# A change to a kernel

A Trainium2 kernel in raw Bass. Each change is traced through the code before it is run; then its result is given, and at the end why.

## The inputs

From the reference program:

~~~python
kernel_name = 'mk_gnn_resnorm_d2_gnn_r8_81a827'
~~~

The reference program's inputs, by name, type and shape:

~~~text
x: float32 [6250, 128]
src: int32 [100000]
dst: int32 [100000]
edge_attr_128: float32 [100000, 128]
edge_type_100: int32 [100000]
L0_gnn_fc_w: float32 [512, 128]
L0_gnn_attn: float32 [100, 4, 128]
L1_gnn_W: float32 [128, 128]
L1_gnn_b: float32 [128]
L1_gnn_a1_w: float32 [128]
L1_gnn_a1_b: float32 [1]
L1_gnn_a2_w: float32 [128]
L1_gnn_a2_b: float32 [1]
~~~

## The kernel

This version passes the check below. Parts that the changes do not touch are left out, as marked.

~~~python
from contextlib import ExitStack
import concourse.bass as bass
from concourse import mybir
ALU = mybir.AluOpType
ACT = mybir.ActivationFunctionType
AX = mybir.AxisListType
F32 = mybir.dt.float32
BF16 = mybir.dt.bfloat16
I32 = mybir.dt.int32
U16 = mybir.dt.uint16
F16 = mybir.dt.float16
P = 128
N = 6250
E = 100000
NP = P * -(-N // P)
BN = 122
BMUL, BSHIFT = 2149, 18
NS = -(-N // BN)
NX = NS * BN
NLAST = N - (NS - 1) * BN
PMAIN = 112
CHUNKS = [(q, min(q + 8, NS)) for q in range(0, NS, 8)]
EARLY = 32
RUNS = [(0, EARLY)] + [c for c in CHUNKS if c[0] >= EARLY]
BY_DVE = [q for q in range(NS) if (q % 4 == 3 if q < EARLY else q % 2 == 1)]
BY_ACT = [q for q in range(NS) if q not in BY_DVE]
HC = 4
HCHUNKS = NS // HC
TG = 4
GE = TG * P
G0 = 4 * -(-E // (4 * GE))
EP = G0 * GE
T0 = G0 * TG
HALF = T0 // 2
G1 = 8 * -(-(G0 + NS) // 8)
G1_LEAST = 8 * -(-G0 // 8)
T1 = G1 * TG
W = 64
NREL, NH = 100, 4
D4 = NH * P
SLOTS = 4
S1 = 8
LAG = 5
AHEAD = 5
D1 = 4
HROW = P + 2
HX = P + 3
OROW = P + 1
BIG = 1.0e30
SLOPE0, SLOPE1, EPS = 0.2, 0.01, 1e-5
J = 32
PARTS3 = 3
RSLOTS = 4
RLAG = 3
CH = -(-T1 // P)
TS = CH * P * P
TRASH = 2 * TS
MAX_PASSES = max(-(-NP // W), GE // J)
PASS_IN = 16 * TG * G0 // SLOTS
PASS_SC = 16 * G0 // SLOTS
PAIR_BITS = 10
def build(nc, x, x_t, e, src_pg, dst_pg, dst_g, rel_g, fcT, attn, WT, Wn, b, a1, a1b, a2, a2b, out):
    with ExitStack() as ctx:
        def sb(name, shape, dt=F32):
            return ctx.enter_context(nc.sbuf_tensor(name, shape, dt))
        def sem(name):
            return ctx.enter_context(nc.semaphore(name))
        def sems(name, n):
            return [sem(f"{name}{i}") for i in range(n)]
        base_dram = nc.dram_tensor("base_dram", (2, G0), I32).ap()
        table = nc.dram_tensor("sorted_edges", (TRASH + NS * J, 1), F32).ap()
        h_dram = nc.dram_tensor("h_rows", (NX, HROW), F32).ap()
        loc_dram = nc.dram_tensor("sorted_sources", (TS // GE, GE), BF16).ap()
# ... lines 74 to 128 left out
        arena = sb("arena", [P, NS * T0 // 2])
# ... lines 130 to 132 left out
        o_all = arena[:, h_end:o_end]
        o_sb = arena[0:BN, h_end:o_end].rearrange("p (b k) -> p b k", b=NS + 1)
        xn = arena[0:BN, o_end:o_end + NS * P].rearrange("p (b k) -> p b k", b=NS)
        accT = sb("accT", [P, max(NP + W, NX)])
# ... lines 137 to 144 left out
        room = sb("room", [P, e_end + 2 * TG * P])
# ... lines 146 to 166 left out
        top = sb("top", [P, 2])
        top_old = sb("top_old", [P, 2])
        dm = sb("dm", [P, SLOTS])
        decay = sb("decay", [P, SLOTS])
        el = sb("el", [P, 2, TG])
        ed = sb("ed", [P, 2, TG])
        pr = sb("pr", [P, 2, TG])
# ... lines 174 to 181 left out
        tab_sum = e_sb[:, :, :, :].rearrange("p s u k -> p (s u k)")[:, 0:CH * P]
        src_i, dst_i = [w_flat[:, j * T0:(j + 1) * T0].bitcast(I32) for j in range(2)]
        mT = accT[:, 0:SLOTS * GE // 2].bitcast(BF16).rearrange("p (s k) -> p s k", s=SLOTS)
        pen = accT[:, S1 * GE // 2:S1 * GE // 2 + SLOTS * GE].rearrange("p (s k) -> p s k", s=SLOTS)
        hg_all = room[:, 0:S1 * TG * HROW].rearrange("p (s u k) -> p s u k", s=S1, u=TG)
        hg = [hg_all[:, k, :, :] for k in range(S1)]
        z_flat = z[:, 0, :, :].rearrange("p a k -> p (a k)")
        y_flat = y[:, 0, :, :].rearrange("p a k -> p (a k)")
        y_high = y[:, 1, :, :].rearrange("p a k -> p (a k)")
# ... lines 191 to 203 left out
        both = z_flat[:, 0:CH * P].bitcast(I32)
        msg_flat = msg[:, :, :, :].rearrange("p s u k -> p (s u k)")
        blk_f, live = [msg_flat[:, j * G1:(j + 1) * G1] for j in range(2)]
        ge = msg_flat[0:NS, 2 * G1:3 * G1]
        s1_parts = msg_flat[:, TG * HROW:TG * HROW + 2 * G1].bitcast(BF16)[:, 0:G1 * PARTS3].rearrange(
            "p (g c) -> p g c", c=PARTS3)
        before = accT[0:NS, 2 * GE:2 * GE + T0]
        before_v = before.rearrange("b (g u) -> b g u", u=TG)
# ... lines 212 to 221 left out
        FP = [ctx.enter_context(nc.psum_tensor(f"FP{i}", [P, 2, 512], F32)) for i in range(2)]
        WP = [ctx.enter_context(nc.psum_tensor(f"WP{i}", [P, 512], F32)) for i in range(2)]
        def turned(q):
            return FP[q // HC % 2][0:BN, 0, q % HC * P:(q % HC + 1) * P]
        def h_raw(q):
            bank = (FP[q // HC % 2][0:BN, 1, :], WP[q // HC % 2][0:BN, :])[q % HC // 2]
            return bank[:, q % 2 * HX:(q % 2 + 1) * HX]
        EPS_T = ctx.enter_context(nc.psum_tensor("EP", [P, 512], F32))
        AP_ = ctx.enter_context(nc.psum_tensor("AP", [P, 512], F32))
        def rows_of(k):
            return FP[k % 2][:, 0, :]
        def back_of(k):
            return (EPS_T[:, 0:2 * TG * PARTS3], FP[0][:, 1, 0:2 * TG * PARTS3])[k % 2]
        def sums_of(k):
            return (AP_[:, 0:OROW], FP[1][:, 1, 0:OROW])[k % 2]
        s_load = sem("s_load")
        s_src = sem("s_src")
        s_win = sem("s_win")
# ... lines 240 to 328 left out
        n_s1t = sem("n_s1t")
# ... lines 330 to 338 left out
        g_in = sems("g_in", S1)
        i1_ready = sem("i1_ready")
        s1_ready = sem("s1_ready")
# ... lines 342 to 347 left out
        v_done = sem("v_done")
        m_ready = sem("m_ready")
        decay_ready = sem("decay_ready")
        ed_ready = sem("ed_ready")
        pr_ready = sem("pr_ready")
        sm_read = sem("sm_read")
        spots_ready = sem("spots_ready")
        h_scaled = sem("h_scaled")
        step_done = sem("step_done")
        st_ready = sem("st_ready")
# ... lines 358 to 360 left out
        NLOADS = 12
        def pass_count(eng):
            eng.wait_ge(s_passes, 1)
            return eng.value_load(passes[0:1, 0:1], min_val=1, max_val=MAX_PASSES)
        def group_count(eng):
            eng.wait_ge(s_count, 1)
            return eng.value_load(more_groups[0:1, 0:1], min_val=0, max_val=G1 - G1_LEAST)
        def meet(eng, p):
            eng.sem_inc(pass_end, 1)
            eng.wait_ge(pass_go, p + 1)
            eng.sem_inc(meet_turn, 1)
# ... lines 372 to 399 left out
            def group(g, k, lead):
                if not lead:
                    sp.wait_ge(f_done, 2 * (g - SLOTS + 1))
                sp.dma_start(e_sb[:, k % SLOTS, :, :],
                             e[bass.ds(g * P, P), :].rearrange("p (u k) -> p u k", u=TG)).then_inc(e_in[k % SLOTS], 16)
                if k >= 2 or not lead:
                    sp.wait_ge(rel_absd, g - 1)
                sp.dma_start(rel_sb[:, k % 2, :],
                             rel_g[bass.ds(g, 1), :].to_broadcast([NREL, GE])).then_inc(rel_in[k % 2], 16)
# ... lines 409 to 424 left out
            def sources(g, k, lead):
                if not lead:
                    sp.wait_ge(mT_ready, g - RSLOTS + 1)
                sp.dma_start(loc_row[:, k % RSLOTS, :],
                             loc_dram[bass.ds(g, 1), :].to_broadcast([P, GE])).then_inc(loc_in[k % RSLOTS], 16)
# ... lines 430 to 457 left out
        def _(pool):
# ... lines 459 to 461 left out
            def group(g, k, lead):
                pool.wait_ge(pk_ready, g + 1)
                if not lead:
                    pool.wait_ge(x_added, g - SLOTS + 1)
                pool.sem_inc(pool_turn, 1)
                for u in range(TG):
                    pool.indirect_dma_start(xg[:, k, u, 0:P], None, x[:, :], bass.IndirectOffsetOnAxis(
                        ap=pks[:, k, u:u + 1], axis=0)).then_inc(xg_in[k], 16)
            def scatter(g, k, lead):
                pool.wait_ge(r_copied, 2 * g + 2)
                if k:
                    pool.wait_ge(sc_in[k - 1], PASS_SC * p + 16 + (g - k) * 4)
                elif not lead:
                    pool.wait_ge(sc_in[SLOTS - 1], PASS_SC * p + g * 4)
                pool.sem_inc(pool_turn, 1)
                pool.indirect_dma_start(table[:, :], bass.IndirectOffsetOnAxis(ap=ridx[:, k:k + 1], axis=0),
                                        runs[:, k, :], None).then_inc(sc_in[k], 16)
            with pool.Fori(0, pass_count(pool)) as p:
# ... lines 480 to 490 left out
                meet(pool, p)
            pool.memset(o_all, 0.0).then_inc(o_zero, 1)
            for c in range(HCHUNKS):
                pool.wait_ge(n_hb, HC * (c + 1))
                pool.dma_start(h_dram.rearrange("(b p) k -> p b k", p=BN)[PMAIN:BN, HC * c:HC * (c + 1), :],
                               h_sb[PMAIN:BN, HC * c:HC * (c + 1), 0:HROW]).then_inc(h_small, 16)
            pool.wait_ge(h_out, 16 * HCHUNKS)
            pool.wait_ge(h_small, 16 * HCHUNKS)
            def group1(g, k, lead):
                pool.wait_ge(i1_ready, g + 1)
                if not lead:
                    pool.wait_ge(step_done, g - S1 + 5)
                pool.sem_inc(pool_turn, 1)
                for u in range(TG):
                    pool.indirect_dma_start(hg[k][:, u, :], None, h_dram[:, :], bass.IndirectOffsetOnAxis(
                        ap=idx1[:, k, u:u + 1], axis=0)).then_inc(g_in[k], 16)
            more = group_count(pool)
            for k in range(S1):
                group1(k, k, True)
            for g in range(S1, G1_LEAST - S1):
                group1(g, g % S1, False)
# ... lines 512 to 522 left out
        def _(act):
# ... lines 524 to 535 left out
            def numbers(g, k, lead):
                if not lead:
                    act.wait_ge(xg_in[k], PASS_IN * p + 16 * TG + (g - k - SLOTS) * 16)
                nc.scalar.activation(pks[:, k, :], pk[:, bass.ds(g, 1), :].rearrange("p o k -> p (o k)"),
                                     ACT.Copy).then_inc(pk_ready, 1)
            def relation(g, k, lead):
                act.wait_ge(rel_in[k % 2], 16 + (g - k % 2) * 8)
                if not (lead and k == 0):
                    act.wait_ge(rel_ready, g)
                nc.scalar.activation(rel_abs[:, :], rel_sb[:, k % 2, :], ACT.Abs,
                                     bias=neg_col[0:NREL, :]).then_inc(rel_absd, 1)
                act.wait_ge(rel_absd, g + 1)
                if k >= 2 or not lead:
                    act.wait_ge(w_done, TG * (g - 1))
                nc.scalar.activation(rel_oh[:, k % 2, :], rel_abs[:, :], ACT.Relu, bias=1.0,
                                     scale=-1.0).then_inc(rel_ready, 1)
            def copy(g, k, lead, u):
                act.wait_ge(w_done, TG * g + u + 1)
                if u % 2 == 0 and not (lead and 2 * k + u // 2 < 2):
                    act.wait_ge(z_done, 2 * g + u // 2 - 1)
                nc.scalar.activation(w_sb[:, u // 2, u % 2, :], WP[u % 2][:, :], ACT.Copy).then_inc(w_copied, 1)
            def blocks(g, k, lead):
                if k >= 2 or not lead:
                    act.wait_ge(r_done, g - 1)
                for u in range(TG):
                    ins = nc.scalar.activation(boh[:, k % 2, u, :],
                                               onehot[:, :, bass.ds(g * TG + u, 1)].rearrange("p b o -> p (b o)"),
                                               ACT.Identity, bias=0.0, scale=pay[:, bass.ds(g * TG + u, 1)])
                ins.then_inc(boh_ready, 1)
            def compact(g, k, lead):
                act.wait_ge(r_done, g + 1)
                if not lead:
                    act.wait_ge(sc_in[k], PASS_SC * p + 16 + (g - k - SLOTS) * 4)
                nc.scalar.activation(runs[:, k, :], EPS_T[0:NS, 0:J], ACT.Copy).then_inc(r_copied, 1)
                nc.scalar.activation(ridx[:, k:k + 1], spot_i[:, bass.ds(g, 1)], ACT.Copy).then_inc(r_copied, 1)
            def step(g, k, lead, left=SLOTS):
                blocks(g, k, lead)
                copy(g, k, lead, 0)
                copy(g, k, lead, 1)
                if left > 1:
                    relation(g + 1, (k + 1) % SLOTS, lead and k < SLOTS - 1)
                copy(g, k, lead, 2)
                if left > 2:
                    numbers(g + 2, (k + 2) % SLOTS, lead and k < SLOTS - 2)
                copy(g, k, lead, 3)
                compact(g, k, lead)
# ... lines 582 to 596 left out
            for c in range(HCHUNKS + 1):
# ... lines 598 to 606 left out
                if c == HCHUNKS // 2:
                    act.wait_ge(t_turned, 1)
                    nc.scalar.activation(both[:, 0:4 * P], EPS_T[:, :], ACT.Copy)
                    nc.scalar.activation(both[:, 4 * P:CH * P], AP_[:, 0:(CH - 4) * P], ACT.Copy).then_inc(t_cast, 1)
            act.wait_ge(s_dec, 1)
            def idx(g, k, lead):
                if not lead:
                    act.wait_ge(g_in[k], 16 * TG + (g - k - S1) * 8)
                nc.scalar.activation(idx1[:, k, :], sd[:, bass.ds(g * TG, TG)], ACT.Copy).then_inc(i1_ready, 1)
            def block_s1(g, k, lead):
                if not lead:
                    act.wait_ge(step_done, g - S1 + 2)
                nc.scalar.activation(mparts[:, k, 0, :], s1_parts[:, bass.ds(g, 1), :].rearrange("p o c -> p (o c)"),
                                     ACT.Copy).then_inc(s1_ready, 1)
            def penalty(g, k, lead):
                act.wait_ge(mT_ready, g + 1)
                if k >= SLOTS or not lead:
                    act.wait_ge(v_done, g - 3)
                nc.scalar.activation(pen[:, k % SLOTS, :], mT[:, k % SLOTS, :], ACT.Identity, bias=neg_big[:, :],
                                     scale=BIG).then_inc(pen_ready, 1)
            def decays(g, k, lead):
                act.wait_ge(m_ready, g + 1)
                if k >= SLOTS or not lead:
                    act.wait_ge(st_ready, g - 3)
                nc.scalar.activation(decay[:, k % SLOTS:k % SLOTS + 1], dm[:, k % SLOTS:k % SLOTS + 1], ACT.Exp).then_inc(decay_ready, 1)
            def probs(g, k, lead):
                act.wait_ge(ed_ready, g + 1)
                if k >= 2 or not lead:
                    act.wait_ge(h_scaled, TG * (g - 1))
                nc.scalar.activation(pr[:, k % 2, :], ed[:, k % 2, :], ACT.Exp).then_inc(pr_ready, 1)
            def scale(g, k, lead):
                act.wait_ge(pr_ready, g + 1)
                for u in range(TG):
                    nc.scalar.activation(hg[k][:, u, 0:P + 1], hg[k][:, u, 0:P + 1], ACT.Identity, bias=0.0,
                                         scale=pr[:, k % 2, u:u + 1]).then_inc(h_scaled, 1)
            def step1(g, k, lead, ahead=True):
                if ahead:
                    penalty(g + 2, (k + 2) % S1, lead and k < S1 - 2)
                if not (lead and k < 2):
                    probs(g - 2, (k - 2) % S1, lead)
                    scale(g - 2, (k - 2) % S1, lead)
                if not (lead and k == 0):
                    decays(g - 1, (k - 1) % S1, lead)
# ... lines 650 to 689 left out
        def _(pe):
            for q in range(NS):
                pe.wait_ge(s_oh, q + 1)
                for hf in range(2):
                    mm = pe.matmul(WP[hf][0:NS, 0:HALF], sel[:, NS - 1 - q:2 * NS - 1 - q],
                                   onehot[:, q, hf * HALF:(hf + 1) * HALF], start=(q == 0), stop=(q == NS - 1))
            mm.then_inc(s_cnt, 1)
            pe.wait_ge(s_pad, 1)
            pe.matmul(EPS_T[0:NS, 0:1], tri[0:NS, 0:NS], pad_f[:, :], start=True, stop=True).then_inc(s_bb, 1)
# ... lines 699 to 721 left out
            def products(g, k, lead, u):
# ... lines 723 to 735 left out
                for j in range(3):
                    mm = pe.matmul(WP[u % 2][:, :], rel_oh[:, k % 2, u * P:(u + 1) * P], at_p[:, j, :],
                                   start=(j == 0), stop=(j == 2))
                mm.then_inc(w_done, 1)
            def aggregate(g, k, lead):
                pe.wait_ge(x_added, g + 1)
                pe.wait_ge(doh_ready, g + 1)
                if not (lead and k == 0):
                    pe.wait_ge(acc_done, g)
                for u in range(TG):
                    mm = pe.matmul(AP_[:, 0:W], msg[:, k % 2, u, :], doh[:, k % 2, u, :], start=(u == 0),
                                   stop=(u == TG - 1))
                mm.then_inc(agg_done, 1)
            def compact(g, k, lead):
                pe.wait_ge(joh_ready, g + 1)
                pe.wait_ge(boh_ready, g + 1)
                if not (lead and k == 0):
                    pe.wait_ge(r_copied, 2 * g)
                for u in range(TG):
                    mm = pe.matmul(EPS_T[0:NS, 0:J], boh[:, k % 2, u, :], joh[:, k % 2, u, :],
                                   start=(u == 0), stop=(u == TG - 1))
                mm.then_inc(r_done, 1)
            def group(g, k, lead):
                products(g, k, lead, 0)
                products(g, k, lead, 1)
                if not (lead and k < 2):
                    aggregate(g - 2, (k - 2) % SLOTS, lead)
                products(g, k, lead, 2)
                products(g, k, lead, 3)
                compact(g, k, lead)
# ... lines 766 to 775 left out
            for c in range(HCHUNKS):
# ... lines 777 to 779 left out
                for q in blocks:
                    mm = pe.transpose(turned(q), accT[:, q * BN:(q + 1) * BN], ident[:, :])
                mm.then_inc(n_tr, 1)
                if c >= 2:
                    pe.wait_ge(n_hb, HC * (c - 1))
                for q in blocks:
                    mm = pe.matmul(h_raw(q), accT[:, q * BN:(q + 1) * BN], wt_sb[:, :], start=True, stop=True)
                mm.then_inc(n_h, 1)
                if c == HCHUNKS // 2 - 2:
                    pe.wait_ge(t_sum, 1)
                    for u in range(CH):
                        mm = pe.transpose((EPS_T, AP_)[u // 4][:, u % 4 * P:(u % 4 + 1) * P],
                                          tab_sum[:, u * P:(u + 1) * P], ident[:, :])
                    mm.then_inc(t_turned, 1)
            pe.wait_ge(n_hb, NS)
            pe.wait_ge(t_cast, 1)
            pe.transpose(EPS_T[0:NS, 0:BN], h_sb[:, :, HX - 1], ident[0:BN, 0:BN]).then_inc(n_s1t, 1)
            pe.wait_ge(n_s1c, 1)
            pe.matmul(AP_[:, 0:G1], s1t[:, :], bg[:, :], start=True, stop=True).then_inc(n_s1g, 1)
            pe.wait_ge(l1_ready, 1)
            def rows(g, k, lead):
                pe.wait_ge(g_in[k], 16 * TG + (g - k) * 8)
                if k >= 2 or not lead:
                    pe.wait_ge(v_done, g - 1)
                for u in range(TG):
                    mm = pe.matmul(rows_of(k)[:, u * P:(u + 1) * P], hg[k][:, u, P + 1:P + 2].to_broadcast([P, P]),
                                   ident[:, :], start=True, stop=True)
                return mm
            def back(g, k, lead):
                pe.wait_ge(m_ready, g + 1)
                pe.wait_ge(s1_ready, g + 1)
                if k >= 2 or not lead:
                    pe.wait_ge(sm_read, g - 1)
                for u in range(TG):
                    mm = pe.matmul(back_of(k)[:, u * 2 * PARTS3:(u + 1) * 2 * PARTS3], mT[:, k % SLOTS, u * P:(u + 1) * P],
                                   mparts[:, k, :, :].rearrange("p c a -> p (c a)"), start=True, stop=True)
                return mm
            def attend(g, k, lead):
                pe.wait_ge(spots_ready, g + 1)
                pe.wait_ge(h_scaled, TG * (g + 1))
                if k >= 2 or not lead:
                    pe.wait_ge(st_ready, g - 1)
                for u in range(TG):
                    mm = pe.matmul(sums_of(k), spots[k % 4][:, u, :], hg[k][:, u, 0:P + 1],
                                   start=(u == 0), stop=(u == TG - 1))
                return mm
            def step1(g, k, lead, ahead=True):
                if ahead:
                    rows(g + 2, (k + 2) % S1, lead and k < S1 - 2)
                mm = back(g, k, lead)
                if not (lead and k < 3):
                    mm = attend(g - 3, (k - 3) % S1, lead)
                mm.then_inc(step_done, 1)
            more = group_count(pe)
            tail = pe.snap(more + (G1_LEAST - S1))
            rows(0, 0, True)
            rows(1, 1, True).then_inc(step_done, 1)
            for k in range(S1):
                step1(k, k, True)
            for g in range(S1, G1_LEAST - 2 * S1):
                step1(g, g % S1, False)
            with pe.Fori(G1_LEAST - 2 * S1, pe.snap(more + (G1_LEAST - 2 * S1 + 1)), S1) as i:
                for k in range(S1):
                    step1(i + k, k, False)
            for k in range(S1):
                step1(tail + k, k, False, k < S1 - 2)
            for k in range(S1 - 3, S1):
                attend(tail + k, k, False).then_inc(step_done, 1)
        @block.vector
        def _(dve):
            v = nc.vector
            steps = [0]
            def link(ins):
                steps[0] += 1
                ins.then_inc(dve_step, 1)
                dve.wait_ge(dve_step, steps[0])
# ... lines 856 to 975 left out
            def members_of(m):
                if m >= 4:
                    dve.wait_ge(s_picked, m - 3)
                v.tensor_scalar(in_pair[m // 2 % 2], pair_b, float(m), None, ALU.is_equal).then_inc(s_member, 1)
# ... lines 980 to 1002 left out
            def window(g, k, lead):
                if k >= 2 or not lead:
                    dve.wait_ge(agg_done, g - 1)
                v.tensor_tensor(doh[:, k % 2, :, :],
                                iota_row[:, 0:W].rearrange("p (o w) -> p o w", o=1).to_broadcast([P, TG, W]),
                                dloc[:, bass.ds(g * TG, TG)].rearrange("p (u o) -> p u o", o=1)
                                .to_broadcast([P, TG, W]), ALU.is_equal).then_inc(doh_ready, 1)
            def records(g, k, lead):
                if not (lead and k < 2):
                    dve.wait_ge(r_done, g - 1)
                v.tensor_tensor(joh[:, k % 2, :, :], iota_row[:, 0:J].rearrange("p (o w) -> p o w", o=1)
                                .to_broadcast([P, TG, J]),
                                rank[:, bass.ds(g * TG, TG)].rearrange("p (u o) -> p u o", o=1)
                                .to_broadcast([P, TG, J]), ALU.is_equal).then_inc(joh_ready, 1)
            def accumulate(g, k, lead):
                r = dve.value_load(base_rep[0:1, bass.ds(g, 1)], min_val=0, max_val=NP)
                dve.wait_ge(agg_done, g + 1)
                if not (lead and k == 0):
                    dve.wait_ge(acc_done, g)
                v.tensor_tensor(accT[:, bass.ds(r, W)], accT[:, bass.ds(r, W)], AP_[:, 0:W],
                                ALU.add).then_inc(acc_done, 1)
            def weigh_pair(g, k, lead, h):
                dve.wait_ge(f_done, 2 * g + h + 1)
                dve.wait_ge(w_copied, TG * g + 2 * h + 2)
                if not (lead and k == 0):
                    dve.wait_ge(y_done, g)
                v.tensor_tensor(z[:, h, :, :], FP[h][:, :, :], w_sb[:, h, :, :], ALU.mult).then_inc(z_done, 1)
            def slope(g, k, lead):
                dve.wait_ge(z_done, 2 * g + 2)
                if not (lead and k == 0):
                    dve.wait_ge(hs_done, g)
                v.scalar_tensor_tensor(y[:, :, :, :], z[:, :, :, :], SLOPE0, z[:, :, :, :], ALU.mult,
                                       ALU.max).then_inc(y_done, 1)
            def halve(g, k, lead):
                dve.wait_ge(y_done, g + 1)
                if not (lead and k == 0):
                    dve.wait_ge(msg_ready, g)
                v.tensor_tensor(hs[:, :, :], y_all[:, :, 0:D4 // 2], y_all[:, :, D4 // 2:D4],
                                ALU.add).then_inc(hs_done, 1)
            def finish(g, k, lead):
                dve.wait_ge(hs_done, g + 1)
                if not (lead and k < 2):
                    dve.wait_ge(agg_done, g - 1)
                v.tensor_tensor(msg[:, k % 2, :, :], hs[:, :, 0:P], hs[:, :, P:2 * P],
                                ALU.add).then_inc(msg_ready, 1)
            def add_x(g, k, lead):
                dve.wait_ge(msg_ready, g + 1)
                dve.wait_ge(xg_in[k], PASS_IN * p + 16 * TG + (g - k) * 16)
                dve.sem_inc(dve_turn, 1)
                v.tensor_tensor(msg[:, k % 2, :, :], msg[:, k % 2, :, :], xg[:, k, :, 0:P],
                                ALU.add).then_inc(x_added, 1)
# ... lines 1054 to 1093 left out
            def moments(first, end):
                for q in range(first, end):
                    ins = v.bn_stats(stats[:, q, :], xn[:, q, :])
                link(ins)
                for q in range(first, end):
                    ins = v.bn_aggr(mv[:, q, :], stats[:, q, :])
                ins.then_inc(n_var, 1)
            def rates(n, run):
                dve.wait_ge(n_std, n)
                link(v.reciprocal(rstd[:, run], rstd[:, run]))
                v.scalar_tensor_tensor(nmr[:, run], mv[:, run, 0], -1.0, rstd[:, run], ALU.mult,
                                       ALU.mult).then_inc(n_rs, 1)
# ... lines 1106 to 1144 left out
            v.tensor_copy(ssf, ss).then_inc(s_ssf, 1)
            dve.wait_ge(n_s1t, 1)
            v.tensor_copy(s1t[:, 0:BN], EPS_T[0:NS, 0:BN]).then_inc(n_s1c, 1)
            dve.wait_ge(n_s1g, 1)
            v.tensor_copy(WP[0][:, 0:P], iota_row[:, :])
# ... lines 1150 to 1155 left out
            link(v.tensor_tensor(s1_rest, s1_rest, s1_parts[:, :, 1], ALU.subtract))
            v.tensor_copy(s1_parts[:, :, 2], s1_rest).then_inc(l1_ready, 1)
            dve.wait_ge(l1_ready, 1)
            def members(g, k, lead):
                dve.wait_ge(loc_in[k % RSLOTS], 16 + (g - k % RSLOTS) * (16 // RSLOTS))
                v.tensor_tensor(mT[:, k % SLOTS, :], loc_row[:, k % RSLOTS, :], WP[1][:, 0:1].to_broadcast([P, GE]),
                                ALU.is_equal).then_inc(mT_ready, 1)
            def update(g, k, lead):
                r = dve.value_load(blk_i[0:1, bass.ds(g, 1)], min_val=0, max_val=NS * OROW)
                dve.wait_ge(step_done, g + 5)
                dve.wait_ge(decay_ready, g + 1)
                if not (lead and k == 0):
                    dve.wait_ge(st_ready, g)
                v.scalar_tensor_tensor(o_all[:, bass.ds(r, OROW)], o_all[:, bass.ds(r, OROW)], decay[:, k % SLOTS:k % SLOTS + 1],
                                       sums_of(k), ALU.mult, ALU.add).then_inc(st_ready, 1)
            def edge_parts(g, k, lead):
                dve.wait_ge(step_done, g + 2)
                v.tensor_reduce(sm[:, :, :], back_of(k).rearrange("p (u c a) -> p u c a", c=2, a=PARTS3), AX.X,
                                ALU.add).then_inc(sm_read, 1)
            def edge_sum(g, k, lead, at):
                dve.wait_ge(sm_read, g + 1)
                v.tensor_tensor(el[:, 0, :], sm[:, :, 0],
                                hg_all[:, bass.ds(at, 1), :, P + 1].rearrange("p o u -> p (o u)"),
                                ALU.add).then_inc(edge_summed, 1)
            def edge_lrelu(g, k, lead):
                dve.wait_ge(edge_summed, g + 1)
                v.scalar_tensor_tensor(el[:, 1, :], el[:, 0, :], SLOPE1, el[:, 0, :], ALU.mult,
                                       ALU.max).then_inc(edge_sloped, 1)
            def edge_shift(g, k, lead):
                dve.wait_ge(edge_sloped, g + 1)
                if k >= 2 or not lead:
                    dve.wait_ge(pr_ready, g - 1)
                v.tensor_tensor(ed[:, k % 2, :], el[:, 1, :], sm[:, :, 1], ALU.subtract).then_inc(ed_ready, 1)
            def maximum(g, k, lead):
                dve.wait_ge(pen_ready, g + 1)
                dve.wait_ge(step_done, g if not lead or k else 1)
                dve.sem_inc(dve_turn, 1)
                v.tensor_tensor_reduce(junk[:, :], pen[:, k % SLOTS, :], rows_of(k), 1.0, -BIG, ALU.add, ALU.max,
                                       vmax[:, :]).then_inc(v_done, 1)
            def max_old(g, k, lead):
                if k >= 1 or not lead:
                    dve.wait_ge(m_ready, g)
                v.tensor_tensor(top_old[:, :], top[:, :], start_b[:, bass.ds(g, 1)].to_broadcast([P, 2]),
                                ALU.min).then_inc(old_ready, 1)
            def max_raw(g, k, lead):
                dve.wait_ge(v_done, g + 1)
                dve.wait_ge(old_ready, g + 1)
                v.scalar_tensor_tensor(top[:, 0:1], vmax[:, :], s1g[:, bass.ds(g, 1)], top_old[:, 0:1], ALU.add,
                                       ALU.max).then_inc(raw_ready, 1)
            def part(at, j):
                return mparts[:, bass.ds(at, 1), 1, j:j + 1].rearrange("p o a -> p (o a)")
            def max_lrelu(g, k, lead, at):
                dve.wait_ge(raw_ready, g + 1)
                v.scalar_tensor_tensor(top[:, 1:2], top[:, 0:1], SLOPE1, top[:, 0:1], ALU.mult, ALU.max)
                v.scalar_tensor_tensor(part(at, 0), top[:, 0:1], SLOPE1, top[:, 0:1], ALU.mult,
                                       ALU.max).then_inc(top_ready, 1)
            def max_rest(g, k, lead, at):
                dve.wait_ge(top_ready, g + 1)
                if k >= SLOTS or not lead:
                    dve.wait_ge(decay_ready, g - 3)
                v.tensor_tensor(rest[:, :], top[:, 1:2], part(at, 0), ALU.subtract)
                v.tensor_tensor(part(at, 1), top[:, 1:2], part(at, 0), ALU.subtract)
                v.tensor_tensor(dm[:, k % SLOTS:k % SLOTS + 1], top_old[:, 1:2], top[:, 1:2], ALU.subtract).then_inc(rest_ready, 1)
            def max_out(g, k, lead, at):
                dve.wait_ge(rest_ready, g + 1)
                v.tensor_tensor(part(at, 2), rest[:, :], part(at, 1), ALU.subtract).then_inc(m_ready, 1)
            dve.wait_ge(s_ssf, 1)
            def spread(g, k, lead):
                v.tensor_tensor(spots[k % 4], WP[0][:, 0:P].rearrange("p (o w) -> p o w", o=1).to_broadcast([P, TG, P]),
                                ssf[:, bass.ds(g * TG, TG)].rearrange("p (u o) -> p u o", o=1)
                                .to_broadcast([P, TG, P]), ALU.is_equal).then_inc(spots_ready, 1)
            def step1(g, k, lead, at, edge_at, ahead=True):
                prev = None if lead and k < 2 else (g - 2, (k - 2) % S1, lead)
                if not (lead and k < LAG):
                    update(g - LAG, (k - LAG) % S1, lead)
                max_old(g, k, lead)
                maximum(g, k, lead)
                if prev:
                    edge_parts(*prev)
                max_raw(g, k, lead)
                if prev:
                    edge_sum(*prev, edge_at)
                max_lrelu(g, k, lead, at)
                if prev:
                    edge_lrelu(*prev)
                max_rest(g, k, lead, at)
                if prev:
                    edge_shift(*prev)
                max_out(g, k, lead, at)
                if ahead:
                    members(g + 2, (k + 2) % S1, lead and k < S1 - 2)
                if prev:
                    spread(*prev)
            dve.wait_ge(o_zero, 1)
            dve.wait_ge(s_blk, 1)
            def weights(q0, q1):
                link(v.tensor_scalar(rstd[:, q0:q1], o_sb[:, q0:q1, P], 1.0e-30, None, ALU.max))
                link(v.reciprocal(rstd[:, q0:q1], rstd[:, q0:q1]))
            def early(j):
                if j == 0:
                    dve.wait_ge(st_ready, tail - LAG + 1)
                    weights(0, EARLY)
                if j < S1 * 2:
                    for q in (2 * j, 2 * j + 1):
                        ins = v.scalar_tensor_tensor(xn[:, q, :], o_sb[:, q, 0:P], rstd[:, q:q + 1], xn[:, q, :],
                                                     ALU.mult, ALU.add)
                    ins.then_inc(n_avg, 1)
                if 1 <= j <= S1 * 2:
                    dve.wait_ge(n_avg, j)
                    for q in (2 * j - 2, 2 * j - 1):
                        ins = v.bn_stats(stats[:, q, :], xn[:, q, :])
                    ins.then_inc(n_stat, 1)
                if j >= 2:
                    dve.wait_ge(n_stat, j - 1)
                    for q in (2 * j - 4, 2 * j - 3):
                        ins = v.bn_aggr(mv[:, q, :], stats[:, q, :])
                    if j == 2 * S1 + 1:
                        ins.then_inc(n_var, 1)
            more = group_count(dve)
            tail = dve.snap(more + (G1_LEAST - 2 * S1))
            members(0, 0, True)
            members(1, 1, True)
            for k in range(S1):
                step1(k, k, True, k, k - 2)
            for g in range(S1, G1_LEAST - 3 * S1):
                step1(g, g % S1, False, g % S1, (g - 2) % S1)
            with dve.Fori(G1_LEAST - 3 * S1, dve.snap(more + (G1_LEAST - 3 * S1 + D1 + 1)), D1) as i:
                half = dve.snap(i & (S1 - D1))
                other = dve.snap(S1 - 2 - half)
                for k in range(D1):
                    step1(i + k, k, False, half + k, half + (k - 2) if k >= 2 else other + k)
            for j in range(2 * S1):
                k = j % S1
                step1(tail + j, k, False, k, (k - 2) % S1, j < 2 * S1 - 2)
                early(j)
            for j in range(2 * S1 - 2, 2 * S1):
                last = (tail + j, j % S1, False)
                dve.wait_ge(ed_ready, tail + j)
                edge_parts(*last)
                edge_sum(*last, j % S1)
                edge_lrelu(*last)
                edge_shift(*last)
                spread(*last)
            early(2 * S1)
            early(2 * S1 + 1)
            for j in range(2 * S1 - LAG, 2 * S1):
                update(tail + j, j % S1, False)
            def average(q0, q1):
                weights(q0, q1)
                for q in range(q0, q1):
                    ins = v.scalar_tensor_tensor(xn[:, q, :], o_sb[:, q, 0:P], rstd[:, q:q + 1], xn[:, q, :],
                                                 ALU.mult, ALU.add)
                link(ins)
                moments(q0, q1)
            def normalise(c):
                q0, q1 = RUNS[c]
                rates(c + 1, slice(q0, q1))
                dve.wait_ge(n_rs, c + 1)
                for q in [q for q in BY_DVE if q0 <= q < q1]:
                    v.tensor_scalar(xn[:, q, :], xn[:, q, :], rstd[:, q:q + 1], nmr[:, q:q + 1], ALU.mult,
                                    ALU.add).then_inc(fin_dve, 1)
            dve.wait_ge(st_ready, dve.snap(more + G1_LEAST))
            for c in range(1, len(RUNS)):
                average(*RUNS[c])
                normalise(c - 1)
            normalise(len(RUNS) - 1)
def kernel(x, src, dst, edge_attr_128, edge_type_100, L0_gnn_fc_w, L0_gnn_attn, L1_gnn_W, L1_gnn_b, L1_gnn_a1_w,
# ... lines 1323 to 1351 left out
    args = [nc.dram_tensor(k, a.shape, mybir.dt.from_np(a.dtype), kind="ExternalInput").ap()
            for k, a in arrays.items()]
    args.append(nc.dram_tensor("out_x2", (N, P), F32, kind="ExternalOutput").ap())
# ... lines 1355 to 1358 left out
~~~

## The check

Each version is built for the chip and then run in the instruction-level simulator with its race detector on. The run must end, and the outputs must be finite and agree with the reference within bounds. A version can fail by a data race, a semaphore race, a deadlock, NaN or inf, wrong values, a read of memory that it has not written, or a refusal by the build. The simulator fills memory that was never written with NaN and refuses most reads of bytes that still belong to an earlier tile. The race detector takes semaphore waits and drains, with what follows from them, as order. Queue order serves between TensorE's matmuls and transposes, except in the row-tile case below; on another engine it does not order a compute instruction's write after an earlier compute instruction's read, whatever the distance. It also counts as data races, when nothing orders them, two engines on one PSUM bank and 32-partition quadrant, reads included; two matmuls from different row tiles of one tiling mode into one bank and quadrant; and two Pool instructions in which different Q7 cores both read or both write the same 16 partitions, the cores being counted from each operand's start partition. A wait on an engine's compute instruction covers its earlier compute instructions. Most reads of SBUF or PSUM bytes last written under another tensor's name are refused, padding included.

## Change 1, to the kernel above

~~~diff
--- before.py
+++ after.py
@@ -32,17 +32,18 @@
 EP = G0 * GE
 T0 = G0 * TG
 HALF = T0 // 2
-G1 = 8 * -(-(G0 + NS) // 8)
-G1_LEAST = 8 * -(-G0 // 8)
+S1 = 16
+G1 = S1 * -(-(G0 + NS) // S1)
+G1_LEAST = S1 * -(-G0 // S1)
 T1 = G1 * TG
 W = 64
 NREL, NH = 100, 4
 D4 = NH * P
 SLOTS = 4
-S1 = 8
-LAG = 5
-AHEAD = 5
-D1 = 4
+LAG = 6
+AHEAD = 11
+IN_ROOM = 8
+G_IN = 16 * TG // S1
 HROW = P + 2
 HX = P + 3
 OROW = P + 1
@@ -167,7 +168,7 @@
         top = sb("top", [P, 2])
         top_old = sb("top_old", [P, 2])
         dm = sb("dm", [P, SLOTS])
-        decay = sb("decay", [P, SLOTS])
+        decay = sb("decay", [P, 2 * SLOTS])
         el = sb("el", [P, 2, TG])
         ed = sb("ed", [P, 2, TG])
         pr = sb("pr", [P, 2, TG])
@@ -182,9 +183,9 @@
         tab_sum = e_sb[:, :, :, :].rearrange("p s u k -> p (s u k)")[:, 0:CH * P]
         src_i, dst_i = [w_flat[:, j * T0:(j + 1) * T0].bitcast(I32) for j in range(2)]
         mT = accT[:, 0:SLOTS * GE // 2].bitcast(BF16).rearrange("p (s k) -> p s k", s=SLOTS)
-        pen = accT[:, S1 * GE // 2:S1 * GE // 2 + SLOTS * GE].rearrange("p (s k) -> p s k", s=SLOTS)
-        hg_all = room[:, 0:S1 * TG * HROW].rearrange("p (s u k) -> p s u k", s=S1, u=TG)
-        hg = [hg_all[:, k, :, :] for k in range(S1)]
+        pen = accT[:, SLOTS * GE:2 * SLOTS * GE].rearrange("p (s k) -> p s k", s=SLOTS)
+        hg = [f[:, j * TG * HROW:(j + 1) * TG * HROW].rearrange("p (u k) -> p u k", u=TG)
+              for f, n in ((room, IN_ROOM), (arena, S1 - IN_ROOM)) for j in range(n)]
         z_flat = z[:, 0, :, :].rearrange("p a k -> p (a k)")
         y_flat = y[:, 0, :, :].rearrange("p a k -> p (a k)")
         y_high = y[:, 1, :, :].rearrange("p a k -> p (a k)")
@@ -205,7 +206,7 @@
         msg_flat = msg[:, :, :, :].rearrange("p s u k -> p (s u k)")
         blk_f, live = [msg_flat[:, j * G1:(j + 1) * G1] for j in range(2)]
         ge = msg_flat[0:NS, 2 * G1:3 * G1]
-        s1_parts = msg_flat[:, TG * HROW:TG * HROW + 2 * G1].bitcast(BF16)[:, 0:G1 * PARTS3].rearrange(
+        s1_parts = msg_flat[:, TG * HROW:TG * HROW + 3 * G1 // 2].bitcast(BF16)[:, 0:G1 * PARTS3].rearrange(
             "p (g c) -> p g c", c=PARTS3)
         before = accT[0:NS, 2 * GE:2 * GE + T0]
         before_v = before.rearrange("b (g u) -> b g u", u=TG)
@@ -229,11 +230,13 @@
         EPS_T = ctx.enter_context(nc.psum_tensor("EP", [P, 512], F32))
         AP_ = ctx.enter_context(nc.psum_tensor("AP", [P, 512], F32))
         def rows_of(k):
-            return FP[k % 2][:, 0, :]
+            return FP[k // 2 % 2][:, k % 2, :]
         def back_of(k):
-            return (EPS_T[:, 0:2 * TG * PARTS3], FP[0][:, 1, 0:2 * TG * PARTS3])[k % 2]
+            bank = (EPS_T, AP_)[k // 2 % 2]
+            return bank[:, k % 2 * 2 * TG * PARTS3:(k % 2 + 1) * 2 * TG * PARTS3]
         def sums_of(k):
-            return (AP_[:, 0:OROW], FP[1][:, 1, 0:OROW])[k % 2]
+            bank, at = (EPS_T, AP_)[k // 2 % 2], 4 * TG * PARTS3 + k % 2 * OROW
+            return bank[:, at:at + OROW]
         s_load = sem("s_load")
         s_src = sem("s_src")
         s_win = sem("s_win")
@@ -499,12 +502,13 @@
             def group1(g, k, lead):
                 pool.wait_ge(i1_ready, g + 1)
                 if not lead:
-                    pool.wait_ge(step_done, g - S1 + 5)
+                    pool.wait_ge(step_done, g - S1 + 8 - k % 2)
                 pool.sem_inc(pool_turn, 1)
                 for u in range(TG):
                     pool.indirect_dma_start(hg[k][:, u, :], None, h_dram[:, :], bass.IndirectOffsetOnAxis(
                         ap=idx1[:, k, u:u + 1], axis=0)).then_inc(g_in[k], 16)
             more = group_count(pool)
+            pool.wait_ge(n_s1t, 1)
             for k in range(S1):
                 group1(k, k, True)
             for g in range(S1, G1_LEAST - S1):
@@ -611,11 +615,11 @@
             act.wait_ge(s_dec, 1)
             def idx(g, k, lead):
                 if not lead:
-                    act.wait_ge(g_in[k], 16 * TG + (g - k - S1) * 8)
+                    act.wait_ge(g_in[k], 16 * TG + (g - k - S1) * G_IN)
                 nc.scalar.activation(idx1[:, k, :], sd[:, bass.ds(g * TG, TG)], ACT.Copy).then_inc(i1_ready, 1)
             def block_s1(g, k, lead):
                 if not lead:
-                    act.wait_ge(step_done, g - S1 + 2)
+                    act.wait_ge(step_done, g - S1 + 4 - k % 2)
                 nc.scalar.activation(mparts[:, k, 0, :], s1_parts[:, bass.ds(g, 1), :].rearrange("p o c -> p (o c)"),
                                      ACT.Copy).then_inc(s1_ready, 1)
             def penalty(g, k, lead):
@@ -626,9 +630,9 @@
                                      scale=BIG).then_inc(pen_ready, 1)
             def decays(g, k, lead):
                 act.wait_ge(m_ready, g + 1)
-                if k >= SLOTS or not lead:
-                    act.wait_ge(st_ready, g - 3)
-                nc.scalar.activation(decay[:, k % SLOTS:k % SLOTS + 1], dm[:, k % SLOTS:k % SLOTS + 1], ACT.Exp).then_inc(decay_ready, 1)
+                if k >= 2 * SLOTS or not lead:
+                    act.wait_ge(st_ready, g - 7)
+                nc.scalar.activation(decay[:, k % (2 * SLOTS):k % (2 * SLOTS) + 1], dm[:, k % SLOTS:k % SLOTS + 1], ACT.Exp).then_inc(decay_ready, 1)
             def probs(g, k, lead):
                 act.wait_ge(ed_ready, g + 1)
                 if k >= 2 or not lead:
@@ -798,9 +802,9 @@
             pe.matmul(AP_[:, 0:G1], s1t[:, :], bg[:, :], start=True, stop=True).then_inc(n_s1g, 1)
             pe.wait_ge(l1_ready, 1)
             def rows(g, k, lead):
-                pe.wait_ge(g_in[k], 16 * TG + (g - k) * 8)
-                if k >= 2 or not lead:
-                    pe.wait_ge(v_done, g - 1)
+                pe.wait_ge(g_in[k], 16 * TG + (g - k) * G_IN)
+                if k >= 4 or not lead:
+                    pe.wait_ge(v_done, g - 3)
                 for u in range(TG):
                     mm = pe.matmul(rows_of(k)[:, u * P:(u + 1) * P], hg[k][:, u, P + 1:P + 2].to_broadcast([P, P]),
                                    ident[:, :], start=True, stop=True)
@@ -808,8 +812,8 @@
             def back(g, k, lead):
                 pe.wait_ge(m_ready, g + 1)
                 pe.wait_ge(s1_ready, g + 1)
-                if k >= 2 or not lead:
-                    pe.wait_ge(sm_read, g - 1)
+                if k >= 4 or not lead:
+                    pe.wait_ge(sm_read, g - 2 - k % 2)
                 for u in range(TG):
                     mm = pe.matmul(back_of(k)[:, u * 2 * PARTS3:(u + 1) * 2 * PARTS3], mT[:, k % SLOTS, u * P:(u + 1) * P],
                                    mparts[:, k, :, :].rearrange("p c a -> p (c a)"), start=True, stop=True)
@@ -817,34 +821,38 @@
             def attend(g, k, lead):
                 pe.wait_ge(spots_ready, g + 1)
                 pe.wait_ge(h_scaled, TG * (g + 1))
-                if k >= 2 or not lead:
-                    pe.wait_ge(st_ready, g - 1)
+                pe.wait_ge(sm_read, g + 2 - k % 2)
+                if k >= 4 or not lead:
+                    pe.wait_ge(st_ready, g - 2 - k % 2)
                 for u in range(TG):
                     mm = pe.matmul(sums_of(k), spots[k % 4][:, u, :], hg[k][:, u, 0:P + 1],
                                    start=(u == 0), stop=(u == TG - 1))
                 return mm
-            def step1(g, k, lead, ahead=True):
+            def pair1(g, k, lead, ahead=True):
                 if ahead:
                     rows(g + 2, (k + 2) % S1, lead and k < S1 - 2)
-                mm = back(g, k, lead)
-                if not (lead and k < 3):
-                    mm = attend(g - 3, (k - 3) % S1, lead)
-                mm.then_inc(step_done, 1)
+                    rows(g + 3, (k + 3) % S1, lead and k < S1 - 2)
+                if not (lead and k < 4):
+                    attend(g - 4, (k - 4) % S1, lead)
+                    attend(g - 3, (k - 3) % S1, lead)
+                back(g, k, lead)
+                back(g + 1, k + 1, lead).then_inc(step_done, 2)
             more = group_count(pe)
             tail = pe.snap(more + (G1_LEAST - S1))
             rows(0, 0, True)
-            rows(1, 1, True).then_inc(step_done, 1)
-            for k in range(S1):
-                step1(k, k, True)
-            for g in range(S1, G1_LEAST - 2 * S1):
-                step1(g, g % S1, False)
+            rows(1, 1, True).then_inc(step_done, 2)
+            for k in range(0, S1, 2):
+                pair1(k, k, True)
+            for g in range(S1, G1_LEAST - 2 * S1, 2):
+                pair1(g, g % S1, False)
             with pe.Fori(G1_LEAST - 2 * S1, pe.snap(more + (G1_LEAST - 2 * S1 + 1)), S1) as i:
-                for k in range(S1):
-                    step1(i + k, k, False)
-            for k in range(S1):
-                step1(tail + k, k, False, k < S1 - 2)
-            for k in range(S1 - 3, S1):
-                attend(tail + k, k, False).then_inc(step_done, 1)
+                for k in range(0, S1, 2):
+                    pair1(i + k, k, False)
+            for k in range(0, S1, 2):
+                pair1(tail + k, k, False, k < S1 - 2)
+            for k in range(S1 - 4, S1, 2):
+                attend(tail + k, k, False)
+                attend(tail + (k + 1), k + 1, False).then_inc(step_done, 2)
         @block.vector
         def _(dve):
             v = nc.vector
@@ -1162,20 +1170,20 @@
                                 ALU.is_equal).then_inc(mT_ready, 1)
             def update(g, k, lead):
                 r = dve.value_load(blk_i[0:1, bass.ds(g, 1)], min_val=0, max_val=NS * OROW)
-                dve.wait_ge(step_done, g + 5)
+                dve.wait_ge(step_done, g + 8 - k % 2)
                 dve.wait_ge(decay_ready, g + 1)
                 if not (lead and k == 0):
                     dve.wait_ge(st_ready, g)
-                v.scalar_tensor_tensor(o_all[:, bass.ds(r, OROW)], o_all[:, bass.ds(r, OROW)], decay[:, k % SLOTS:k % SLOTS + 1],
+                v.scalar_tensor_tensor(o_all[:, bass.ds(r, OROW)], o_all[:, bass.ds(r, OROW)], decay[:, k % (2 * SLOTS):k % (2 * SLOTS) + 1],
                                        sums_of(k), ALU.mult, ALU.add).then_inc(st_ready, 1)
             def edge_parts(g, k, lead):
-                dve.wait_ge(step_done, g + 2)
+                dve.wait_ge(step_done, g + 4 - k % 2)
                 v.tensor_reduce(sm[:, :, :], back_of(k).rearrange("p (u c a) -> p u c a", c=2, a=PARTS3), AX.X,
                                 ALU.add).then_inc(sm_read, 1)
             def edge_sum(g, k, lead, at):
                 dve.wait_ge(sm_read, g + 1)
                 v.tensor_tensor(el[:, 0, :], sm[:, :, 0],
-                                hg_all[:, bass.ds(at, 1), :, P + 1].rearrange("p o u -> p (o u)"),
+                                hg[at][:, :, P + 1],
                                 ALU.add).then_inc(edge_summed, 1)
             def edge_lrelu(g, k, lead):
                 dve.wait_ge(edge_summed, g + 1)
@@ -1188,7 +1196,7 @@
                 v.tensor_tensor(ed[:, k % 2, :], el[:, 1, :], sm[:, :, 1], ALU.subtract).then_inc(ed_ready, 1)
             def maximum(g, k, lead):
                 dve.wait_ge(pen_ready, g + 1)
-                dve.wait_ge(step_done, g if not lead or k else 1)
+                dve.wait_ge(step_done, g + 2 - k % 2)
                 dve.sem_inc(dve_turn, 1)
                 v.tensor_tensor_reduce(junk[:, :], pen[:, k % SLOTS, :], rows_of(k), 1.0, -BIG, ALU.add, ALU.max,
                                        vmax[:, :]).then_inc(v_done, 1)
@@ -1253,14 +1261,14 @@
                 link(v.reciprocal(rstd[:, q0:q1], rstd[:, q0:q1]))
             def early(j):
                 if j == 0:
-                    dve.wait_ge(st_ready, tail - LAG + 1)
+                    dve.wait_ge(st_ready, tail - LAG + 2)
                     weights(0, EARLY)
-                if j < S1 * 2:
+                if j < EARLY // 2:
                     for q in (2 * j, 2 * j + 1):
                         ins = v.scalar_tensor_tensor(xn[:, q, :], o_sb[:, q, 0:P], rstd[:, q:q + 1], xn[:, q, :],
                                                      ALU.mult, ALU.add)
                     ins.then_inc(n_avg, 1)
-                if 1 <= j <= S1 * 2:
+                if 1 <= j <= EARLY // 2:
                     dve.wait_ge(n_avg, j)
                     for q in (2 * j - 2, 2 * j - 1):
                         ins = v.bn_stats(stats[:, q, :], xn[:, q, :])
@@ -1269,37 +1277,35 @@
                     dve.wait_ge(n_stat, j - 1)
                     for q in (2 * j - 4, 2 * j - 3):
                         ins = v.bn_aggr(mv[:, q, :], stats[:, q, :])
-                    if j == 2 * S1 + 1:
+                    if j == EARLY // 2 + 1:
                         ins.then_inc(n_var, 1)
             more = group_count(dve)
-            tail = dve.snap(more + (G1_LEAST - 2 * S1))
+            tail = dve.snap(more + (G1_LEAST - S1))
             members(0, 0, True)
             members(1, 1, True)
             for k in range(S1):
                 step1(k, k, True, k, k - 2)
-            for g in range(S1, G1_LEAST - 3 * S1):
+            for g in range(S1, G1_LEAST - 2 * S1):
                 step1(g, g % S1, False, g % S1, (g - 2) % S1)
-            with dve.Fori(G1_LEAST - 3 * S1, dve.snap(more + (G1_LEAST - 3 * S1 + D1 + 1)), D1) as i:
-                half = dve.snap(i & (S1 - D1))
-                other = dve.snap(S1 - 2 - half)
-                for k in range(D1):
-                    step1(i + k, k, False, half + k, half + (k - 2) if k >= 2 else other + k)
-            for j in range(2 * S1):
-                k = j % S1
-                step1(tail + j, k, False, k, (k - 2) % S1, j < 2 * S1 - 2)
-                early(j)
-            for j in range(2 * S1 - 2, 2 * S1):
-                last = (tail + j, j % S1, False)
-                dve.wait_ge(ed_ready, tail + j)
+            with dve.Fori(G1_LEAST - 2 * S1, dve.snap(more + (G1_LEAST - 2 * S1 + 1)), S1) as i:
+                for k in range(S1):
+                    step1(i + k, k, False, k, (k - 2) % S1)
+            for k in range(S1):
+                step1(tail + k, k, False, k, (k - 2) % S1, k < S1 - 2)
+                if k:
+                    early(k - 1)
+            for k in range(S1 - 2, S1):
+                last = (tail + k, k, False)
+                dve.wait_ge(ed_ready, tail + k)
                 edge_parts(*last)
-                edge_sum(*last, j % S1)
+                edge_sum(*last, k)
                 edge_lrelu(*last)
                 edge_shift(*last)
                 spread(*last)
-            early(2 * S1)
-            early(2 * S1 + 1)
-            for j in range(2 * S1 - LAG, 2 * S1):
-                update(tail + j, j % S1, False)
+            for j in range(S1 - 1, EARLY // 2 + 2):
+                early(j)
+            for k in range(S1 - LAG, S1):
+                update(tail + k, k, False)
             def average(q0, q1):
                 weights(q0, q1)
                 for q in range(q0, q1):
~~~

### Trace

1. The hunks, in order.
 - Constants: S1 16 (was 8), G1 256 (248), G1_LEAST 208 (200), LAG 6, AHEAD 11, G_IN = 64/16 = 4, IN_ROOM 8; D1 goes.
 - `decay` gets 8 columns.
 - `pen` is re-expressed; `hg` becomes 8 slots in `room` plus 8 in `arena`; `hg_all` goes.
 - `s1_parts` slice length changes.
 - `rows_of`, `back_of` and `sums_of` get new PSUM places.
 - Pool: wait for slot reuse, and `n_s1t`.
 - ACT: `idx`, `block_s1`, `decays` waits.
 - PE: `rows`, `back`, `attend` waits; `pair1` replaces `step1`; `step_done` goes up by 2.
 - DVE: waits of `update`, `edge_parts`, `maximum`; static `hg[at]`; `early` limits; a loop of 16 steps; the tail.

2. Sizes. NS = 52, G0 = 196, T0 = 784, T1 = 1024. CH was ceil(992/128) = 8 and is ceil(1024/128) = 8, so TS stays 131072 and `loc_dram` has 256 rows, exactly G1. `both` holds 1024 columns, exactly T1. `s1_parts` ends at 520 + 384 = 904 of `msg`'s 1024, and holds 768 bf16 = G1*3. `live` ends at 512, below 520. `pen` starts at 4*512 = 2048, where 8*512/2 also put it. SBUF growth is a few hundred bytes where visible; the total cannot be formed from the printed lines.

3. Does `hg` in `arena` hit live data? Eight slots take 8*4*130 = 4160 floats from offset 0. The line for `h_end` is left out, but the `h_sb` rows, 52*131 = 6812 floats, fit ahead of `o_all` and `xn` (6812 + 6837 + 6656 = 20305 of 20384). `h_sb` is read by the two DMA sets and by `pe.transpose(EPS_T[0:NS, 0:BN], h_sb[:, :, HX - 1], ...)`. Pool waits for `h_out`, `h_small` and the new `n_s1t`, which that transpose raises. The transpose waits for `n_hb` and `t_cast`, neither of which needs a layer-two gather. Each gather fills all 130 columns on 128 partitions, under the name `arena`. The old bytes are finished with.

4. `step_done` values. The first two `rows` give 2; `pair1(g)`, g even, ends at g + 4. With `more` = 0 the PE runs g = 0..14, 16..174, one loop trip 176..190, tail 192..206; with 48 the loop starts at 176, 192, 208, 224 and the tail at 240. With N groups the last pair gives N + 2, the two closing attends N + 4 and N + 6.
 - `update(g)`: even g is attended in `pair1(g+4)`, ending g + 8; odd g in `pair1(g+3)`, ending g + 7. The wait is `g + 8 - k % 2`. LAG = 6 keeps parity. N - 1 waits for N + 6, which arrives.
 - `edge_parts(g)`: g + 4, or g + 3 for odd. Agrees.
 - `maximum(g)`: `rows(g)` is in `pair1(g-2)`, ending g + 2, or for odd g in `pair1(g-3)`, ending g + 1. g = 0 and 1 wait for 2.
 All the values waited for are even and PE alone raises the semaphore.

5. PSUM banks, where DVE and PE must not meet. Rows: slots 0..3 have FP0/0, FP0/1, FP1/0, FP1/1, one bank each. `rows(g)` waits for `v_done` g - 3, so the `maximum(g-4)` read of that bank is over. Back and sums: pairs alternate between EP and AP; columns 0:24, 24:48, 48:177, 177:306 are disjoint. `pair1(g)` touches one bank, since g - 4 and g share it. Its first write there, `attend(g-4)`, waits for `sm_read` g - 2 (parts through g - 3 read) and `st_ready` g - 6 (updates through g - 7). Those are all the reads of that bank before this pair. `edge_parts(g)` and `update(g-4)` come only after g + 4, and the bank is next touched in `pair1(g+4)`, under the same waits. The Trainium skill's PSUM page says a start clears the written bits of the whole bank; each four-matmul attend finishes in PE order before the next start, so no partial sum loses its bits.

6. First use of the banks. Now `rows(1)` enters FP0/1 early; that bank held `h_raw`, whose readers are covered by `pe.wait_ge(n_hb, NS)`. EP and AP were read by DVE before `l1_ready`: the `s1t` copy is earlier on DVE, and the AP copy is in left-out lines. The wait on a later DVE instruction covers earlier ones.

7. Slot reuse.
 - `hg`: Pool waits for `g - S1 + 8 - k % 2`, the attend of g - 16; that needs `h_scaled`, hence `ed_ready`, hence `edge_sum`'s read.
 - `g_in`: 64 per group, so for g = k + 16j the wait is 64 + 64j. Correct.
 - `mparts`: `block_s1` waits for the pair that ran `back(g-16)`; DVE's own parts follow `maximum(g)`, far later.
 - `decay`: `decays(g)` waits for `st_ready` g - 7, so `update(g-8)` is done; both sides index modulo 8. `dm` keeps 4 with `decay_ready` g - 3.
 - `mT`: `members(g+2)` replaces g - 2, after `maximum(g)` waited for the pair holding `back(g-2)`, both parities, and for `pen_ready` g + 1.
 - `spots`: `spread(g-2)` replaces g - 6, after `update(g-6)` in the same step. In the tail `spread(N-2)` has no such update before it. Is it a race? `edge_parts(N-2)` waits for N + 2, whose pair ran attends N - 6 and N - 5. Ordered.

8. `sm`, on one engine: for odd g, `edge_parts(g-2)` waits only for g + 1, whose pair needs just `m_ready` g - 1. Could it overwrite `sm` before `edge_shift(g-3)` has read it? `max_old(g)` waits for `m_ready` g, set by `max_out(g-1)`, which follows that `edge_shift` on DVE. This also orders `el` and `top_old`.

9. Deadlock, middle trip, g even. DVE step g wants `pair1(g-2)`: `m_ready` g (step g - 1), `spots_ready` g - 4 (step g - 3), `sm_read` g - 4 (step g - 3), `st_ready` g - 8, scales of g - 5 (ACT step g - 3, fed by `edge_shift` at DVE step g - 3). `penalty(g)` in ACT step g - 2 needs `members(g)` from DVE step g - 2. Pool's gather g + 1 needs `i1_ready` g + 2 and, of `step_done`, only g - 8. If `block_s1` runs AHEAD = 11 steps ahead it wants about `step_done` g - 1 at ACT step g, long past; that call is left out. At the end `attend(N-2)` needs `st_ready` N - 4, reached by updates N - 6 and N - 5 at N + 2. No cycle.

10. `early`. DVE tail is N - 16 before and after. `early(0)` now follows step tail + 1, with `update(tail-5)`, so st_ready is tail - 4 = tail - LAG + 2. The 20 groups left go with at least the 20 blocks from 32 on, as block NS takes padding. j runs 0..14, then 15, 16, 17, so `n_var` at 17 fires.

11. Operands. `hg[at][:, :, P + 1]` is [P, 4], matching `sm[:, :, 0]`, both from partition 0. `then_inc(step_done, 2)` on a matmul: the Trainium skill's overview lists compute semaphores as incrementing by 1, so this is a real question for the build; no printed line shows it refused. Left-out users of `D1` or `hg_all`, and the rounding of `more_groups`, cannot be seen. About 205 real groups are to be expected, which round to 208 by 8 or by 16.

12. No fault is found in the printed lines. The riskiest new access is the gather into `arena` over `h_sb`, closed by `pool.wait_ge(n_s1t, 1)`; next is the shared EP/AP bank, closed by `pe.wait_ge(sm_read, g + 2 - k % 2)`. What remains is the increment by 2 and unseen SBUF room. The forecast is a pass.

Verdict before the run: it passes the check (chance of passing: 80 in 100).

### Result

The version passed the check. It also gave the right result on a Trainium2 chip.

## Why change 1 passed

A near version failed with a data race:

~~~text
PsumBankConflict: PSUM bank conflict (core 0): PE WRITE(EP) and the earlier DVE READ(EP) both use PSUM bank 6, partitions 0-31, and nothing orders them: the earlier instruction is DVE instruction #2205 and engine PE is only synchronized with DVE instructions through #2199.
Prior Instruction I-40050 : DVE TensorReduce wait:S[step_done]>=4 out=[dt.float32@sm_set:[[8, 128], [1, 8]]] in=[dt.float32@EP_set+24:[[512, 128], [3, 8], [1, 3]]] op=AluOpType.add axis=AxisListType.X  update:S[sm_read]++1
[cut]
~~~

From that version to this one:

~~~diff
--- before.py
+++ after.py
@@ -231,10 +231,11 @@
         AP_ = ctx.enter_context(nc.psum_tensor("AP", [P, 512], F32))
         def rows_of(k):
-            return FP[k % 2][:, k // 2 % 2, :]
+            return FP[k // 2 % 2][:, k % 2, :]
         def back_of(k):
-            return EPS_T[:, k % 4 * 2 * TG * PARTS3:(k % 4 + 1) * 2 * TG * PARTS3]
+            bank = (EPS_T, AP_)[k // 2 % 2]
+            return bank[:, k % 2 * 2 * TG * PARTS3:(k % 2 + 1) * 2 * TG * PARTS3]
         def sums_of(k):
-            home, at = ((EPS_T, 8 * TG * PARTS3), (EPS_T, 8 * TG * PARTS3 + OROW), (AP_, 0), (AP_, OROW))[k % 4]
-            return home[:, at:at + OROW]
+            bank, at = (EPS_T, AP_)[k // 2 % 2], 4 * TG * PARTS3 + k % 2 * OROW
+            return bank[:, at:at + OROW]
         s_load = sem("s_load")
         s_src = sem("s_src")
@@ -813,5 +814,5 @@
                 pe.wait_ge(s1_ready, g + 1)
                 if k >= 4 or not lead:
-                    pe.wait_ge(sm_read, g - 3)
+                    pe.wait_ge(sm_read, g - 2 - k % 2)
                 for u in range(TG):
                     mm = pe.matmul(back_of(k)[:, u * 2 * PARTS3:(u + 1) * 2 * PARTS3], mT[:, k % SLOTS, u * P:(u + 1) * P],
@@ -821,6 +822,7 @@
                 pe.wait_ge(spots_ready, g + 1)
                 pe.wait_ge(h_scaled, TG * (g + 1))
+                pe.wait_ge(sm_read, g + 2 - k % 2)
                 if k >= 4 or not lead:
-                    pe.wait_ge(st_ready, g - 3)
+                    pe.wait_ge(st_ready, g - 2 - k % 2)
                 for u in range(TG):
                     mm = pe.matmul(sums_of(k), spots[k % 4][:, u, :], hg[k][:, u, 0:P + 1],
~~~

The place most likely to break is the PSUM bank that holds both `back_of` and `sums_of`. The rule comes from the message and the PSUM skill page: PE writing and DVE reading one bank and quadrant must be ordered, even at disjoint columns.

Here `bank = (EPS_T, AP_)[k // 2 % 2]` alternates the bank by pair. `pair1(0)` uses EP, `pair1(2)` uses AP, and `pair1(4)` returns to EP. Its first write there is `attend(0)`, held by `pe.wait_ge(sm_read, g + 2 - k % 2)`, that is 2, so both `edge_parts` reads are over. The `st_ready` wait orders the `update` reads likewise.

The near version put every `back_of` in EP. Its named read, `EP_set+24` with `step_done>=4`, is `edge_parts(1)`. The PE write is not identified; likely it is `back(2)`. That one had no `sm_read` wait (`k >= 4 or not lead`), and its `m_ready` 3 covers DVE only through `max_out(2)`, one step before `edge_parts(1)`. That would be #2199 against #2205. `back(3)` waits for `m_ready` 4, which already follows that read.

The PSUM page gives such a collision as a real hardware error; the near version on a chip is not run.

The trace in hindsight. Step 5 decided it: one bank per pair, with `sm_read` g - 2 and `st_ready` g - 6 before the first write; both recount correctly. The pass settles step 12's doubts, `then_inc(step_done, 2)` and the unseen SBUF room. Steps resting on left-out lines or a guess: 3 (`h_end`), 6 (the AP copy), 9 (the AHEAD call), 10 (a group in every block from 32 on) and 11 (about 205 groups).

To carry over. When PSUM results are moved to new banks and handed over in pairs, take each DVE read and find the next PE write to the same bank, any column; check that a wait on that read precedes it, from the first pairs on.
